# A change to a kernel

A Trainium2 kernel in Tile for eight cores. Each change is traced through the code before it is run; then its result is given, and at the end why.

## The inputs

From the reference program:

~~~python
kernel_name = 'mk_seq_postln_d1_jaxref_r4_73cf97'
~~~

The reference program's inputs, by name, type and shape, before any split over the cores:

~~~text
L0_attn_hidden_states: bfloat16 [2, 1024, 512]
L0_attn_Wq: bfloat16 [512, 2048]
L0_attn_Wk: bfloat16 [512, 2048]
L0_attn_Wv: bfloat16 [512, 2048]
L0_attn_Wo: bfloat16 [2048, 512]
L0_ffn_w_router: bfloat16 [512]
L0_ffn_wq: bfloat16 [512, 2048]
L0_ffn_bq: bfloat16 [2048]
L0_ffn_wk: bfloat16 [512, 1024]
L0_ffn_bk: bfloat16 [1024]
L0_ffn_wv: bfloat16 [512, 1024]
L0_ffn_bv: bfloat16 [1024]
L0_ffn_wo: bfloat16 [2048, 512]
L0_ffn_w_gate: bfloat16 [512, 2048]
L0_ffn_w_up: bfloat16 [512, 2048]
L0_ffn_w_down: bfloat16 [2048, 512]
L0_ffn_ln1_w: bfloat16 [512]
L0_ffn_ln2_w: bfloat16 [512]
~~~

## The kernel

This version passes the check below.

~~~python
import numpy as np
import concourse.bass as bass
from concourse import mybir
BF = mybir.dt.bfloat16
F16 = mybir.dt.float16
F32 = mybir.dt.float32
U32 = mybir.dt.uint32
ACT = mybir.ActivationFunctionType
ALU = mybir.AluOpType
AX = mybir.AxisListType
ALL = ("core_a", "core_b", "hbm")
def input_shard_spec():
    return {
        "L0_attn_Wq": (None, ALL),
        "L0_attn_Wk": (None, ALL),
        "L0_attn_Wv": (None, ALL),
        "L0_ffn_wq": (None, ALL),
        "L0_ffn_bq": (ALL,),
        "L0_ffn_wk": (None, ALL),
        "L0_ffn_bk": (ALL,),
        "L0_ffn_wv": (None, ALL),
        "L0_ffn_bv": (ALL,),
    }
def _tables():
    pos = np.arange(1024, dtype=np.float32)
    inv = (1.0 / 10000.0 ** (np.arange(0, 128, 2, dtype=np.float32) / np.float32(128))).astype(np.float32)
    ang = (pos[:, None] * inv[None, :]).astype(np.float32)
    cs = np.concatenate([np.cos(ang)] * 2 + [np.sin(ang)] * 2, axis=1).reshape(8, 128, 256)
    tok = (np.arange(8)[:, None, None] * 128 + np.arange(128)[None, :, None] + np.array([0, 1024])[None, None, :])
    r, q = np.arange(8)[:, None], np.arange(8)[None, :]
    thr = np.where(q < r, 1e-37, np.where(q == r, -3e38, 0.0)).astype(np.float32)
    thr = np.broadcast_to(thr[:, None, :], (8, 128, 8)).copy()
    own = np.where(np.arange(128)[:, None] < np.arange(128)[None, :], 1e-37, 0.0)
    return cs.astype(np.float16), tok.astype(np.float16), thr, own
def kernel(tc, ins, outs):
    import ml_dtypes
    nc = tc.nc
    out = outs[0]
    x = ins["L0_attn_hidden_states"]
    G8 = [list(range(8))]
    SC = 128.0 ** -0.5
    cs_np, tok_np, thr_np, own_np = _tables()
    cs_d = nc.inline_tensor(cs_np, name="cs_table")
    tok_d = nc.inline_tensor(tok_np, name="tok_table")
    thr_d = nc.inline_tensor(thr_np, name="thr_table")
    thro_d = nc.inline_tensor(own_np.astype(ml_dtypes.bfloat16), name="own_table")
    eye = np.eye(128, dtype=np.float32)
    eyeb_d = nc.inline_tensor(eye.astype(ml_dtypes.bfloat16), name="eye_bf")
    eyeh_d = nc.inline_tensor(eye.astype(np.float16), name="eye_h")
    eyef_d = nc.inline_tensor(eye, name="eye_f")
    iota_d = nc.inline_tensor(np.broadcast_to(np.arange(128, dtype=np.float16), (128, 128)).copy(), name="iota_f")
    corner = np.zeros((128, 384), np.float32)
    corner[64:, 0:64] = -1e30
    corner[:64, 320:384] = -1e30
    corner_d = nc.inline_tensor(corner.astype(ml_dtypes.bfloat16), name="corner")
    neg_d = nc.inline_tensor((eye * -1e30).astype(ml_dtypes.bfloat16), name="neg_eye")
    selm = np.zeros((128, 2, 128), np.float16)
    selm[0, 0, :] = 1.0
    selm[1:3, 1, :] = 1.0
    selm_d = nc.inline_tensor(selm, name="selm")
    nc.scalar.preload_act_table_set("natural_log_exp_and_others")
    with tc.sbuf_pool(name="w", bufs=1) as wp, tc.psum_pool(name="ps", bufs=2) as pp:
        pid = nc.sync.partition_id()
        def load(shape, dt, name, src, eng=None):
            t = wp.tile(shape, dt, name=name)
            (eng or nc.sync).dma_start(out=t[:], in_=src)
            return t
        idle = wp.tile([128, 512], BF, name="idle", tag="to0")
        nc.vector.memset(idle[:], 0.0)
        xx = wp.tile([128, 8192], BF, name="xx", tag="big")
        x0 = xx[:, 0:4096].rearrange("p (t d) -> p t d", d=512)
        xT0 = xx[:, 4096:8192].rearrange("p (k t) -> p k t", t=1024)
        x0v = x[0, :, :].rearrange("(t p) d -> p t d", p=128)
        nc.sync.dma_start(out=x0[:, 0:2, :], in_=x0v[:, 0:2, :])
        eyeb = load([128, 128], BF, "eyeb", eyeb_d[:, :])
        wqkv = [wp.tile([128, 4, 256], BF, name=f"w{nm}_sb") for nm in "qkv"]
        def loadw(i, eng):
            nm = ("L0_attn_Wq", "L0_attn_Wk", "L0_attn_Wv")[i]
            eng.dma_start(out=wqkv[i][:], in_=ins[nm].rearrange("(k p) n -> p k n", p=128))
        nc.sync.dma_start(out=x0[:, 2:4, :], in_=x0v[:, 2:4, :])
        loadw(0, nc.sync)
        loadw(1, nc.sync)
        nc.sync.dma_start(out=x0[:, 4:6, :], in_=x0v[:, 4:6, :])
        nc.sync.dma_start(out=x0[:, 6:8, :], in_=x0v[:, 6:8, :])
        loadw(2, nc.sync)
        cornerb = load([128, 384], BF, "cornerb", corner_d[:, :])
        nege = load([128, 128], BF, "nege", neg_d[:, :])
        eyeh = load([128, 128], F16, "eyeh", eyeh_d[:, :])
        xr = load([128, 2, 512], BF, "xr", x[:, bass.ds(pid * 128, 128), :].rearrange("b p d -> p b d"))
        cst = load([128, 256], F16, "cst", cs_d[bass.ds(pid, 1), :, :].rearrange("a p d -> (a p) d"))
        tok = load([128, 2], F16, "tok", tok_d[bass.ds(pid, 1), :, :].rearrange("a p d -> (a p) d"))
        wo_sb = wp.tile([128, 16, 512], BF, name="wo_sb")
        thr = load([128, 8], F32, "thr", thr_d[bass.ds(pid, 1), :, :].rearrange("a p r -> (a p) r"))
        thro = load([128, 128], BF, "thro", thro_d[:, :])
        eyef = load([128, 128], F32, "eyef", eyef_d[:, :])
        iota = load([128, 128], F16, "iota", iota_d[:, :])
        selt = load([128, 2, 128], F16, "selt", selm_d[:, :, :])
        wr = load([128, 512], BF, "wr", ins["L0_ffn_w_router"][:].partition_broadcast(128))
        ln_bf = wp.tile([128, 2, 4], BF, name="ln_bf")
        nc.sync.dma_start(out=ln_bf[:, 0, :], in_=ins["L0_ffn_ln1_w"].rearrange("(k p) -> p k", p=128))
        nc.sync.dma_start(out=ln_bf[:, 1, :], in_=ins["L0_ffn_ln2_w"].rearrange("(k p) -> p k", p=128))
        fin_w = wp.tile([128, 4, 512], BF, name="fin_w", tag="t4")
        nc.sync.dma_start(out=fin_w[:, :, 0:256], in_=ins["L0_ffn_wq"].rearrange("(k p) n -> p k n", p=128))
        nc.sync.dma_start(out=fin_w[:, :, 256:384], in_=ins["L0_ffn_wk"].rearrange("(k p) n -> p k n", p=128))
        nc.sync.dma_start(out=fin_w[:, :, 384:512], in_=ins["L0_ffn_wv"].rearrange("(k p) n -> p k n", p=128))
        bias_r = wp.tile([1, 384], BF, name="bias_r")
        nc.sync.dma_start(out=bias_r[:, 0:256], in_=ins["L0_ffn_bq"][:].unsqueeze(0))
        nc.sync.dma_start(out=bias_r[:, 256:384], in_=ins["L0_ffn_bk"][:].unsqueeze(0))
        bv_bf = wp.tile([128, 1], BF, name="bv_bf")
        nc.sync.dma_start(out=bv_bf[:], in_=ins["L0_ffn_bv"].rearrange("(h p) -> p h", p=128))
        fwo_sb = wp.tile([128, 16, 512], BF, name="fwo_sb")
        wg_sb = wp.tile([128, 4, 2048], BF, name="wg_sb")
        wd_sb = wp.tile([128, 16, 512], BF, name="wd_sb")
        def pieces(dst, nm, pat):
            src = ins[nm].rearrange(pat, p=128)
            n = dst.shape[1] // 4
            return [(dst[:, n * i : n * (i + 1), :], src[:, n * i : n * (i + 1), :]) for i in range(4)]
        bulk = pieces(wo_sb, "L0_attn_Wo", "(h p) n -> p h n") + pieces(fwo_sb, "L0_ffn_wo", "(h p) n -> p h n")
        bulk += pieces(wg_sb, "L0_ffn_w_gate", "(k p) n -> p k n") + pieces(wd_sb, "L0_ffn_w_down", "(h p) n -> p h n")
        def wait_for(d, inst):
            tc.add_manual_dep(
                d.ins,
                inst.ins.name,
                mybir.DependencyInfo(mybir.DependencyClass.Sync, mybir.DependencyReason.DATA),
                reason="bulk transfers leave the queues free for the exchanges",
            )
        def load_after(inst, n):
            for _ in range(n):
                dst, src = bulk.pop(0)
                wait_for(nc.sync.dma_start(out=dst, in_=src), inst)
        def behind(inst, prev):
            if prev is not None:
                tc.add_manual_dep(
                    inst.ins,
                    prev.ins.name,
                    mybir.DependencyInfo(mybir.DependencyClass.NoSync, mybir.DependencyReason.DATA),
                    reason="issue order",
                )
        ones_f = wp.tile([128, 128], F32, name="ones_f")
        nc.gpsimd.memset(ones_f[:], 1.0)
        ones_h = wp.tile([128, 1], F16, name="ones_h")
        nc.gpsimd.memset(ones_h[:], 1.0)
        mean_h = wp.tile([128, 128], F16, name="mean_h")
        nc.gpsimd.memset(mean_h[:], 1.0 / 512.0)
        eps5 = wp.tile([128, 1], F32, name="eps5")
        nc.gpsimd.memset(eps5[:], 1e-5)
        epsq = wp.tile([128, 1], F32, name="epsq")
        nc.gpsimd.memset(epsq[:], 0.25e-5)
        eps6 = wp.tile([128, 1], F32, name="eps6")
        nc.gpsimd.memset(eps6[:], 1e-6)
        ext = wp.tile([128, 2, 128], F16, name="ext")
        nc.gpsimd.memset(ext[:], 0.0)
        nc.gpsimd.tensor_copy(ext[:, :, 0], tok[:])
        ln_f = wp.tile([128, 2, 4], F32, name="ln_f")
        nc.gpsimd.tensor_copy(ln_f[:], ln_bf[:])
        bv_f = wp.tile([128, 1], F32, name="bv_f")
        nc.gpsimd.tensor_copy(bv_f[:], bv_bf[:])
        w7 = wp.tile([128, 4, 640], F16, name="w7")
        lnq = wp.tile([128, 4], F32, name="lnq")
        nc.gpsimd.tensor_scalar_mul(lnq[:], ln_f[:, 0, :], SC)
        for k in range(4):
            nc.gpsimd.tensor_scalar_mul(w7[:, k, 0:256], fin_w[:, k, 0:256], lnq[:, k : k + 1])
            nc.gpsimd.tensor_scalar_mul(w7[:, k, 256:384], fin_w[:, k, 256:384], ln_f[:, 0, k : k + 1])
            nc.gpsimd.tensor_scalar_mul(w7[:, k, 512:640], fin_w[:, k, 384:512], ln_f[:, 0, k : k + 1])
        nc.gpsimd.tensor_scalar_mul(w7[:, :, 384:448], w7[:, :, 320:384], -1.0)
        nc.gpsimd.tensor_copy(w7[:, :, 448:512], w7[:, :, 256:320])
        brow = wp.tile([128, 512], F16, name="brow")
        nc.gpsimd.memset(brow[:], 0.0)
        nc.gpsimd.tensor_scalar_mul(brow[0:1, 0:256], bias_r[:, 0:256], SC)
        nc.gpsimd.tensor_copy(brow[0:1, 256:384], bias_r[:, 256:384])
        nc.gpsimd.tensor_scalar_mul(brow[0:1, 384:448], brow[0:1, 320:384], -1.0)
        nc.gpsimd.tensor_copy(brow[0:1, 448:512], brow[0:1, 256:320])
        wsum = wp.tile([128, 1], F32, name="wsum")
        minus = wp.tile([128, 1], F16, name="minus")
        nc.gpsimd.tensor_scalar_mul(minus[:], eyeh[:, 0:1], -1.0)
        xT1 = wp.tile([128, 8, 4, 128], BF, name="xT1")
        rh = [[wp.tile([128, 8, 128], F16, name=f"rh{b}{h}") for h in range(2)] for b in range(2)]
        sall = [wp.tile([128, 8, 1], F32, name=f"sall{b}") for b in range(2)]
        rx = [wp.tile([128, 8, 64], F16, name=f"rx{b}") for b in range(2)]
        rxe = [wp.tile([128, 8, 48], F16, name=f"rxe{b}") for b in range(2)]
        hall = [wp.tile([128, 8, 64], F16, name=f"hall{b}") for b in range(2)]
        call = [wp.tile([128, 8, 96], F16, name=f"call{b}") for b in range(2)]
        ra = wp.tile([128, 8, 2, 2, 16], F16, name="ra")
        tall = [wp.tile([128, 8, 512], BF, name=f"tall{b}") for b in range(2)]
        fin_all = wp.tile([128, 2, 512], BF, name="fin_all")
        idx_all = wp.tile([128, 2], F32, name="idx_all")
        def ps(tag, shape, dt=F32):
            return pp.tile(shape, dt, name=f"ps_{tag}", tag=tag)
        shared = [xT1[:], fin_all[:], idx_all[:], ra[:]]
        for b in range(2):
            shared += [rh[b][0][:], rh[b][1][:], sall[b][:], rx[b][:], rxe[b][:], hall[b][:], call[b][:], tall[b][:]]
        with tc.collective(replica_groups=G8, shared_outs=shared, sems=20) as cc:
            sems = list(cc.sems)
            order = tc.manual_schedule(engines={mybir.EngineType.PE, mybir.EngineType.DVE, mybir.EngineType.Activation})
            order.__enter__()
            def exchange(dst, src, **kw):
                s = sems.pop()
                n = cc.remote_dma_broadcast_einops(dst, src, remote_sem=s, **kw)
                sent = cc.last_trigger
                cc.wait_inc(s, n, acquire=[dst])
                return sent
            def allgather(dst, src, pat="R p f -> S p R f", **kw):
                return exchange(dst, src, repeat=pat, **kw)
            def alltoall(dst, src):
                return exchange(dst, src, rearrange="R p S f -> S p R f")
            def xpose(t):
                pt = ps("A" if t % 2 else "B", [128, 4, 128], BF)
                for k in range(4):
                    nc.tensor.transpose(pt[:, k, :], x0[:, t, k * 128 : (k + 1) * 128], eyeb[:])
                if t % 2:
                    nc.scalar.activation(xT0[:, :, t * 128 : (t + 1) * 128], pt[:], ACT.Copy)
                else:
                    nc.vector.tensor_copy(xT0[:, :, t * 128 : (t + 1) * 128], pt[:])
            QT = [[wp.tile([128, 1024], F16, name=f"QT{b}{h}", tag=f"QT{h}") for h in range(2)] for b in range(2)]
            KT = [[wp.tile([128, 1024], F16, name=f"KT{b}{h}", tag=f"KT{h}") for h in range(2)] for b in range(2)]
            V = [wp.tile([128, 8, 256], F16, name=f"V{b}") for b in range(2)]
            def xcols(b, k, t0, t1):
                if b == 0:
                    return xT0[:, k, t0 * 128 : t1 * 128]
                return xT1[:, t0:t1, k, :] if t1 - t0 > 1 else xT1[:, t0, k, :]
            def proj(dst, w_sb, b, h, scale, c, gate=None):
                pq = ps("A", [128, 512])
                for k in range(4):
                    m = nc.tensor.matmul(pq[:], w_sb[:, k, h * 128 : (h + 1) * 128], xcols(b, k, 4 * c, 4 * c + 4), start=(k == 0), stop=(k == 3))
                    if k == 0:
                        behind(m, gate)
                nc.scalar.activation(dst[:, c * 512 : (c + 1) * 512], pq[:], ACT.Copy, scale=scale)
            def projV(b, t2, gate=None):
                pv = ps("A", [128, 2, 256])
                for u in range(2):
                    for k in range(4):
                        t = 2 * t2 + u
                        m = nc.tensor.matmul(pv[:, u, :], xcols(b, k, t, t + 1), wqkv[2][:, k, :], start=(k == 0), stop=(k == 3))
                        if u == 0 and k == 0:
                            behind(m, gate)
                nc.scalar.activation(V[b][:, 2 * t2 : 2 * t2 + 2, :], pv[:], ACT.Copy)
            def warm(n, tag="A", cols=512, src=None):
                w = ps(tag, [128, 512])
                src = wo_sb[:, 0, :] if src is None else src
                for _ in range(n):
                    nc.tensor.matmul(w[:, 0:cols], src[:, 0:128], src[:, 0:cols], start=True, stop=True)
            class Pair:
                pass
            def scores(b, h, i0):
                o = Pair()
                o.b, o.h, o.i0, o.rng, o.p, o.sm = b, h, i0, [], [], []
                banks = []
                for i in (i0, i0 + 1):
                    lo, hi = max(0, i - 1), min(7, i + 1)
                    n = hi - lo + 1
                    off = lo - (i - 1)
                    o.rng.append((i, lo, n, off))
                    s = ps("S", [128, 384])
                    banks.append(s)
                    a, e = off * 128, (off + n) * 128
                    nc.tensor.matmul(s[:, a:e], QT[b][h][:, i * 128 : (i + 1) * 128], KT[b][h][:, lo * 128 : (hi + 1) * 128], start=True, stop=True)
                for (i, lo, n, off), s in zip(o.rng, banks):
                    a, e = off * 128, (off + n) * 128
                    nmx = wp.tile([128, 1], F32, name="nmx", bufs=4)
                    sn = wp.tile([128, 384], F32, name="sn", bufs=3)
                    nc.vector.tensor_tensor_reduce(sn[:, a:e], s[:, a:e], cornerb[:, a:e], -1.0, 3e38, ALU.add, ALU.min, nmx[:])
                    p = wp.tile([128, 384], F16, name="p", bufs=4)
                    sm = wp.tile([128, 1], F32, name="sm", bufs=4)
                    nc.scalar.activation(p[:, a:e], sn[:, a:e], ACT.Exp, bias=nmx[:], scale=-1.0, accum_out=sm[:])
                    o.p.append(p)
                    o.sm.append(sm)
                return o
            def normalise(o):
                for (i, lo, n, off), p, sm in zip(o.rng, o.p, o.sm):
                    a, e = off * 128, (off + n) * 128
                    rs = wp.tile([128, 1], F32, name="rs", bufs=4)
                    nc.vector.reciprocal(rs[:], sm[:])
                    nc.vector.tensor_scalar_mul(p[:, a:e], p[:, a:e], rs[:])
            def transposes(o):
                o.tp = ps("T", [128, 2, 384], F16)
                for (i, lo, n, off), p in zip(o.rng, o.p):
                    for c in range(n):
                        c0 = (off + c) * 128
                        o.last = nc.tensor.transpose(o.tp[:, i - o.i0, c0 : c0 + 128], p[:, c0 : c0 + 128], eyeh[:])
            def probs(o, eng):
                o.pT = wp.tile([128, 768], F16, name="pT", bufs=3)
                a = o.rng[0][3] * 128
                e = 384 + (o.rng[1][3] + o.rng[1][2]) * 128
                tpf = o.tp[:].rearrange("p u f -> p (u f)")
                if eng == "both":
                    nc.vector.tensor_copy(o.pT[:, a:384], tpf[:, a:384])
                    nc.scalar.activation(o.pT[:, 384:e], tpf[:, 384:e], ACT.Copy)
                elif eng == "dve":
                    nc.vector.tensor_copy(o.pT[:, a:e], tpf[:, a:e])
                else:
                    nc.scalar.activation(o.pT[:, a:e], tpf[:, a:e], ACT.Copy)
            def values(o, av):
                for i, lo, n, off in o.rng:
                    for c in range(n):
                        c0 = (i - o.i0) * 384 + (off + c) * 128
                        nc.tensor.matmul(av[:, (i % 4) * 128 : (i % 4 + 1) * 128], V[o.b][:, lo + c, o.h * 128 : (o.h + 1) * 128], o.pT[:, c0 : c0 + 128], start=(c == 0), stop=(c == n - 1))
            def Q(b, h, c):
                return lambda: proj(QT[b][h], wqkv[0], b, h, SC, c)
            def K(b, h, c):
                return lambda: proj(KT[b][h], wqkv[1], b, h, 1.0, c)
            def Vp(b, t2):
                return lambda: projV(b, t2)
            z = [wp.tile([128, 512], F16, name=f"z{b}") for b in range(2)]
            cr = [wp.tile([128, 1], F32, name=f"cr{b}") for b in range(2)]
            sc = [wp.tile([128, 1], F32, name=f"sc{b}") for b in range(2)]
            xsT = wp.tile([128, 4, 2, 16], F32, name="xsT")
            hown = wp.tile([128, 2, 64], F16, name="hown")
            cow = wp.tile([128, 2, 6, 16], F16, name="cow")
            qx = [wp.tile([128, 2, 2, 128], F16, name=f"qx{b}") for b in range(2)]
            kx = [wp.tile([128, 2, 2, 128], F16, name=f"kx{b}") for b in range(2)]
            ga = wp.tile([128, 8, 2, 2, 16], F16, name="ga")
            fv = [wp.tile([128, 128], F16, name=f"fv{b}") for b in range(2)]
            Y = [None, None]
            def wo_part(b, h, g0=0, g1=8):
                if h == 0 and g0 == 0:
                    Y[b] = ps("A", [128, 512])
                    nc.tensor.matmul(Y[b][:], eyeb[:], xr[:, b, :], start=True, stop=False)
                for g in range(g0, g1):
                    m = nc.tensor.matmul(Y[b][:], rh[b][h][:, g, :], wo_sb[:, 2 * g + h, :], start=False, stop=(h == 1 and g == 7))
                return m
            lnst = {}
            def score_stats(b):
                y = Y[b]
                st = wp.tile([128, 6], F32, name="st")
                mv = wp.tile([128, 2], F32, name="mv", bufs=2)
                nc.vector.bn_stats(st[:], y[:])
                nc.vector.bn_aggr(mv[:], st[:])
                rstd = wp.tile([128, 1], F32, name="rstd", bufs=2)
                nc.scalar.activation(rstd[:], mv[:, 1:2], ACT.Ln, bias=eps5[:])
                nc.scalar.activation(rstd[:], rstd[:], ACT.Exp, scale=-0.5)
                lnst[b] = mv, rstd
            def score_send(b):
                y, (mv, rstd) = Y[b], lnst[b]
                yw = wp.tile([128, 1], F32, name="yw")
                junk = wp.tile([128, 512], BF, name="junk", tag="sn", bufs=3)
                nc.vector.scalar_tensor_tensor(junk[:], y[:], 1.0, wr[:], ALU.mult, ALU.mult, accum_out=yw[:])
                t0 = wp.tile([128, 1], F32, name="t0")
                nc.vector.tensor_scalar(t0[:], mv[:, 0:1], wsum[:], yw[:], ALU.mult, ALU.subtract)
                nc.vector.scalar_tensor_tensor(sc[b][:], t0[:], -1.0, rstd[:], ALU.mult, ALU.mult)
                allgather(sall[b][:], sc[b][:])
            def score_rows(b):
                y, (mv, rstd) = Y[b], lnst[b]
                nmr = wp.tile([128, 1], F32, name="nmr")
                nc.vector.scalar_tensor_tensor(nmr[:], mv[:, 0:1], -1.0, rstd[:], ALU.mult, ALU.mult)
                nc.scalar.activation(z[b][:], y[:], ACT.Identity, bias=nmr[:], scale=rstd[:])
                nc.vector.tensor_copy(ext[:, b, 1:2], sc[b][:])
                nc.vector.tensor_sub(ext[:, b, 2:3], sc[b][:], ext[:, b, 1:2])
                nc.vector.tensor_scalar(cr[b][:], mv[:, 1:2], rstd[:], rstd[:], ALU.mult, ALU.mult)
                nc.scalar.activation(cr[b][:], cr[b][:], ACT.Ln, bias=epsq[:])
                nc.scalar.activation(cr[b][:], cr[b][:], ACT.Exp, scale=-0.5)
            tos = {}
            def make_rows(b):
                tos[b] = wp.tile([128, 512], BF, name="to", tag=f"to{b}")
                nc.scalar.activation(tos[b][:], z[b][:], ACT.Copy, scale=cr[b][:])
            def spread_rows(b):
                return allgather(tall[b][:], tos[b][:])
            def store_rows(b, inst):
                d = nc.sync.dma_start(out=out[b, :, :].rearrange("(r p) f -> p r f", p=128), in_=tall[b][:])
                wait_for(d, inst)
            srs = [wp.tile([128, 128], F32, name=f"srs{b}", tag="srs") for b in range(2)]
            gms = {}
            POOL_R = (6, 7)
            dgs = {}
            def own_diag(b):
                dgs[b] = wp.tile([128, 128], F32, name="dg", tag="sn", bufs=3)
                nc.vector.tensor_scalar_mul(dgs[b][:], eyef[:], sc[b][:])
            def own_row(b):
                srow = ps("B", [128, 128])
                nc.tensor.matmul(srow[:], ones_f[:], dgs[b][:], start=True, stop=True)
                nc.scalar.activation(srs[b][:], srow[:], ACT.Copy)
            def compare(b):
                gms[b] = wp.tile([128, 9, 128], F16, name="gm", tag="t4") if b == 0 else gms[0]
                gm = gms[b]
                nc.vector.scalar_tensor_tensor(gm[:, 8, :], srs[b][:], sc[b][:], thro[:], ALU.subtract, ALU.is_lt)
                for r in range(8):
                    eng = nc.gpsimd if r in POOL_R else nc.vector
                    gms["last"] = eng.tensor_scalar(gm[:, r, :], srs[b][:], sall[b][:, r, :], thr[:, r : r + 1], ALU.subtract, ALU.is_lt)
            sel = wp.tile([128, 128], F16, name="sel")
            def rank(b):
                rk = ps("B", [128, 1])
                for n, r in enumerate((8, 0, 1, 2, 3, 4, 5, 6, 7)):
                    nc.tensor.matmul(rk[:], gms[b][:, r, :], ones_h[:], start=(n == 0), stop=(n == 8))
                nc.vector.tensor_scalar(sel[:], iota[:], rk[:], None, ALU.is_equal)
            gxt = {}
            def gather_x(b):
                gxt[b] = gx_t = wp.tile([128, 896], F16, name="gx", tag=f"KT{b}")
                gx = gx_t[:, 0:512].rearrange("p (s k c) -> p s k c", s=8, k=4)
                for u in range(2):
                    g = ps("T", [128, 2, 128])
                    for k in (0, 1):
                        nc.tensor.matmul(g[:, k, :], z[b][:, (2 * u + k) * 128 : (2 * u + k + 1) * 128], sel[:], start=True, stop=True)
                    gv = g[:].rearrange("p k (s c) -> p s k c", c=16)
                    if u == 0 or b == 0:
                        nc.scalar.activation(gx[:, :, 2 * u : 2 * u + 2, :], gv, ACT.Copy)
                    else:
                        nc.vector.tensor_copy(gx[:, :, 2:4, :], gv)
                return alltoall(rx[b][:], gx.rearrange("p s k c -> p s (k c)"))
            def gather_e(b):
                ge = gxt[b][:, 512:896].rearrange("p (s k c) -> p s k c", s=8, k=3)
                g = ps("T", [128, 3, 128])
                for k, lhs in enumerate((ext[:, b, :], cst[:, 0:128], cst[:, 128:256])):
                    nc.tensor.matmul(g[:, k, :], lhs, sel[:], start=True, stop=True)
                gv = g[:].rearrange("p k (s c) -> p s k c", c=16)
                if b == 0:
                    nc.scalar.activation(ge, gv, ACT.Copy)
                else:
                    nc.vector.tensor_copy(ge, gv)
                alltoall(rxe[b][:], ge.rearrange("p s k c -> p s (k c)"))
            sqs = {}
            def own_slots(b):
                xs = ps("A", [128, 64])
                for r in range(8):
                    nc.tensor.matmul(xs[:], eyeh[:], rx[b][:, r, :], start=(r == 0), stop=(r == 7))
                nc.scalar.activation(hown[:, b, :], xs[:], ACT.Copy)
                allgather(hall[b][:], hown[:, b, :])
                sqs[b] = wp.tile([128, 64], F16, name="sqo")
                nc.scalar.activation(sqs[b][:], xs[:], ACT.Square)
            def own_rows(b):
                ms = ps("T", [128, 16])
                for k in range(4):
                    nc.tensor.matmul(ms[:], mean_h[:], sqs[b][:, k * 16 : (k + 1) * 16], start=(k == 0), stop=(k == 3))
                lnm = wp.tile([128, 16], F32, name="lnm")
                nc.scalar.activation(lnm[:], ms[:], ACT.Ln, bias=eps6[:])
                xe = ps("T", [128, 48])
                for r in range(8):
                    nc.tensor.matmul(xe[:], eyeh[:], rxe[b][:, r, :], start=(r == 0), stop=(r == 7))
                co = cow[:, b]
                rro = wp.tile([128, 16], F32, name="rro")
                nc.vector.tensor_copy(co[:, 5, :], xe[:, 0:16])
                nc.scalar.activation(rro[:], lnm[:], ACT.Exp, scale=-0.5)
                nc.scalar.activation(co[:, 3, :], lnm[:], ACT.Exp, scale=0.5)
                nc.scalar.activation(co[:, 4, :], lnm[:], ACT.Exp, scale=-0.5)
                nc.vector.tensor_mul(co[:, 0:2, :], xe[:, 16:48].rearrange("p (j c) -> p j c", c=16), rro[:].unsqueeze(1).broadcast_to([128, 2, 16]))
                nc.vector.scalar_tensor_tensor(co[:, 2, :], xe[:, 16:32], -1.0, rro[:], ALU.mult, ALU.mult)
                allgather(call[b][:], co.rearrange("p j c -> p (j c)"))
            mk = [wp.tile([128, 128], BF, name=f"mk{b}") for b in range(2)]
            class Qkv:
                def __init__(self, b):
                    self.b, self.H, self.C = b, hall[b], call[b]
                    self.nk = 128 * (b + 1)
                    self.res, self.rs, self.pT = {}, {}, {}
                def project(self, i0, i1):
                    if i0 == 0:
                        self.pq = ps("A" if self.b else "S", [128, 4, 128])
                    for i in range(i0, i1):
                        for k in range(4):
                            nc.tensor.matmul(self.pq[:, i, :], w7[:, k, i * 128 : (i + 1) * 128], self.H[:, :, k * 16 : (k + 1) * 16], start=(i == 0 and k == 0), stop=False)
                def start(self):
                    self.hT = wp.tile([128, 4, 128], F16, name="hT", bufs=2)
                    self.eT = wp.tile([128, 2, 128], F16, name="eT", bufs=2)
                    nc.scalar.activation(self.hT[:].rearrange("p k (r c) -> p k r c", c=16), self.H[:].rearrange("p r (k c) -> p k r c", c=16), ACT.Copy)
                def tokens(self, prev):
                    behind(nc.gpsimd.tensor_copy(self.eT[:].rearrange("p j (r c) -> p j r c", c=16), self.C[:, :, 64:96].rearrange("p r (j c) -> p j r c", c=16)), prev)
                def keys(self):
                    b = self.b
                    nc.tensor.matmul(pkey[:, b * 128 : (b + 1) * 128], selt[:, 0, :], self.eT[:, 1, :], start=True, stop=True)
                    nc.tensor.matmul(pkey[:, 256 + 2 * b : 257 + 2 * b], self.eT[:, 1, :], minus[:], start=True, stop=True)
                    nc.tensor.matmul(pkey[:, 257 + 2 * b : 258 + 2 * b], self.eT[:, 0, :], eyeh[:, 0:1], start=True, stop=True)
                def mask(self):
                    b = self.b
                    nc.scalar.activation(mk[b][:], pkey[:, b * 128 : (b + 1) * 128], ACT.Relu, bias=col[:, 2 * b : 2 * b + 1])
                def bias(self):
                    for i in range(4):
                        nc.tensor.matmul(self.pq[:, i, :], brow[:, i * 128 : (i + 1) * 128], self.C[:, :, 48:64], start=False, stop=(i == 3))
                def vals(self):
                    for k in range(4):
                        nc.tensor.matmul(pv[:, self.b, :], self.hT[:, k, :], w7[:, k, 512:640], start=(k == 0), stop=(k == 3))
                def vals_out(self):
                    nc.scalar.activation(fv[self.b][:], pv[:, self.b, :], ACT.Copy, scale=col[:, 2 * self.b + 1 : 2 * self.b + 2])
                def rope(self):
                    b = self.b
                    pk = self.pq[:, 2:4, :].rearrange("p i (r c) -> p i r c", c=16)
                    for j in range(2):
                        cs = self.C[:, :, j * 16 : (j + 2) * 16].rearrange("p r (j c) -> p j r c", c=16)
                        nc.vector.tensor_mul(kx[b][:, j].rearrange("p i (r c) -> p i r c", c=16), pk, cs)
                    cs = self.C[:, :, 0:32].rearrange("p r (j c) -> p j r c", c=16)
                    for h in range(2):
                        q = self.pq[:, h, :].rearrange("p (r c) -> p r c", c=16).unsqueeze(1).broadcast_to([128, 2, 8, 16])
                        nc.vector.tensor_mul(qx[b][:, h].rearrange("p j (r c) -> p j r c", c=16), q, cs)
                def score(self, h):
                    b, nk = self.b, self.nk
                    s = ps("A" if b else "S", [128, 256])
                    o = b * 128
                    for j in range(2):
                        for u in range(2):
                            nc.tensor.matmul(s[:, o : o + 128], qx[b][:, h, j, :], kx[b][:, j, u, :], start=(j == 0 and u == 0), stop=False)
                    if b == 1:
                        for j in range(2):
                            for u in range(2):
                                nc.tensor.matmul(s[:, 0:128], qx[b][:, h, j, :], kx[0][:, j, u, :], start=False, stop=False)
                    nc.tensor.matmul(s[:, o : o + 128], nege[:], mk[b][:], start=False, stop=True)
                    nmx = wp.tile([128, 1], F32, name="fnmx", bufs=4)
                    nc.vector.tensor_reduce(nmx[:], s[:, 0:nk], axis=AX.X, op=ALU.max, negate=True)
                    p = wp.tile([128, 256], F16, name="fp", bufs=4)
                    sm = wp.tile([128, 1], F32, name="fsm", bufs=4)
                    nc.scalar.activation(p[:, 0:nk], s[:, 0:nk], ACT.Exp, bias=nmx[:], accum_out=sm[:])
                    self.res[h] = (p, sm)
                def inverse(self, h):
                    self.rs[h] = wp.tile([128, 1], F32, name="frs", bufs=4)
                    nc.vector.reciprocal(self.rs[h][:], self.res[h][1][:])
                def norm(self, h):
                    p, sm = self.res[h]
                    nc.vector.tensor_scalar_mul(p[:, 0 : self.nk], p[:, 0 : self.nk], self.rs[h][:])
                def turn(self, h0, h1, eng):
                    b, nk = self.b, self.nk
                    tp = ps("T", [128, (h1 - h0) * nk], F16)
                    self.pT[h0] = wp.tile([128, 256], F16, name="fpT", bufs=4)
                    for c in range(b + 1):
                        for h in range(h0, h1):
                            o = (c * (h1 - h0) + h - h0) * 128
                            nc.tensor.transpose(tp[:, o : o + 128], self.res[h][0][:, c * 128 : (c + 1) * 128], eyeh[:])
                    if eng == "act":
                        nc.scalar.activation(self.pT[h0][:], tp[:], ACT.Copy)
                    else:
                        nc.vector.tensor_copy(self.pT[h0][:], tp[:])
                def av(self, h0, h1, tag, eng):
                    b, n = self.b, (h1 - h0) * 128
                    av = ps(tag, [128, n])
                    for c in range(b + 1):
                        nc.tensor.matmul(av[:], fv[c][:], self.pT[h0][:, c * n : (c + 1) * n], start=(c == 0), stop=(c == b))
                    gv = ga[:, :, b, h0:h1, :]
                    avv = av[:].rearrange("p (h s c) -> p s h c", s=8, c=16)
                    if eng == "act":
                        nc.scalar.activation(gv, avv, ACT.Identity, bias=bv_f[:])
                    else:
                        nc.vector.tensor_scalar_add(gv, avv, bv_f[:])
            slots = [(b, h, i0) for b in range(2) for h in range(2) for i0 in (0, 2, 4, 6)]
            warm(11, "S", 256, idle[:])
            for t in range(4):
                xpose(t)
            warm(3, "S", 256, idle[:])
            Q(0, 0, 0)()
            K(0, 0, 0)()
            for t in range(4, 8):
                xpose(t)
            o = {0: scores(*slots[0])}
            Q(0, 0, 1)()
            K(0, 0, 1)()
            normalise(o[0])
            pt = ps("T", [128, 4, 128], BF)
            for k in range(4):
                nc.tensor.transpose(pt[:, k, :], xr[:, 1, k * 128 : (k + 1) * 128], eyeb[:])
            xT1o = wp.tile([128, 512], BF, name="xT1o", tag="to0")
            ev = nc.vector.tensor_copy(xT1o[:], pt[:].rearrange("p k t -> p (k t)"))
            allgather(xT1[:].rearrange("p r k t -> p r (k t)"), xT1o[:])
            load_after(ev, 2)
            fill = [
                [Vp(0, 0), Vp(0, 1)],
                [Vp(0, 2), Q(0, 1, 0)],
                [K(0, 1, 0), Vp(0, 3)],
                [K(0, 1, 1), Q(0, 1, 1)],
                [Q(1, 0, 0)],
                [K(1, 0, 0)],
                [K(1, 0, 1), Vp(1, 0)],
                [Vp(1, 1), Q(1, 0, 1)],
                [Q(1, 1, 0)],
                [Vp(1, 2), K(1, 1, 0)],
                [Vp(1, 3), K(1, 1, 1)],
                [Q(1, 1, 1)],
                [lambda: wo_part(0, 0, 0, 4)],
                [lambda: wo_part(0, 0, 4, 8)],
                [lambda: wo_part(1, 0, 0, 4)],
                [lambda: wo_part(1, 0, 4, 8)],
            ]
            nload = [2, 2, 2, 1, 1, 2, 2, 1, 0, 2, 2, 1, 0, 0, 0, 0]
            state = {}
            def finish_values(m):
                b, h, i0 = slots[m]
                if i0 == 0:
                    state["aT"] = wp.tile([128, 8, 128], F16, name="aT", bufs=2)
                if i0 % 4 == 0:
                    state["av"] = ps("B", [128, 512])
                values(o[m], state["av"])
            def evac_values(m):
                b, h, i0 = slots[m]
                if i0 % 4 == 2:
                    q4 = (i0 // 4) * 4
                    avv = state["av"][:].rearrange("p (a f) -> p a f", f=128)
                    if m >= 9:
                        nc.vector.tensor_copy(state["aT"][:, q4 : q4 + 2, :], avv[:, 0:2, :])
                        nc.scalar.activation(state["aT"][:, q4 + 2 : q4 + 4, :], avv[:, 2:4, :], ACT.Copy)
                    else:
                        nc.vector.tensor_copy(state["aT"][:, q4 : q4 + 4, :], avv)
                if i0 == 6:
                    alltoall(rh[b][h][:], state["aT"][:])
            for n in range(16):
                if n < 15:
                    o[n + 1] = scores(*slots[n + 1])
                fs = fill[n]
                fs[0]()
                if n > 0:
                    finish_values(n - 1)
                transposes(o[n])
                if n > 0:
                    evac_values(n - 1)
                probs(o[n], "both" if n >= 10 else "dve" if n % 2 else "act")
                if n < 15:
                    normalise(o[n + 1])
                if n == 4:
                    wu_t = wp.tile([128, 8192], BF, name="wu_t", tag="big")
                    wu_sb = wu_t[:].rearrange("p (k n) -> p k n", k=4)
                    bulk.extend(pieces(wu_sb, "L0_ffn_w_up", "(k p) n -> p k n"))
                if n == 6:
                    nc.vector.reduce_sum(wsum[:], wr[:], axis=AX.X)
                for fn in fs[1:]:
                    fn()
                if n == 15:
                    finish_values(15)
                    evac_values(15)
                load_after(o[n].last, nload[n])
            assert not bulk
            wo_part(0, 1)
            score_stats(0)
            wo_part(1, 1)
            score_send(0)
            own_diag(0)
            score_stats(1)
            score_rows(0)
            score_send(1)
            own_diag(1)
            own_row(0)
            compare(0)
            rank(0)
            warm(8, "S")
            own_row(1)
            score_rows(1)
            compare(1)
            behind(gather_x(0), gms["last"])
            warm(6, "S")
            gather_e(0)
            rank(1)
            make_rows(0)
            warm(2, "S")
            gather_x(1)
            gather_e(1)
            own_slots(0)
            make_rows(1)
            warm(3, "S")
            own_rows(0)
            warm(2, "S", 256)
            q0 = Qkv(0)
            q1 = Qkv(1)
            own_slots(1)
            q0.start()
            q0.project(0, 1)
            own_rows(1)
            q0.project(1, 4)
            q0.bias()
            q1.start()
            q1.project(0, 4)
            q1.bias()
            q0.rope()
            sent = spread_rows(0)
            sent = spread_rows(1)
            q0.tokens(sent)
            q1.tokens(sent)
            for b in range(2):
                behind(nc.gpsimd.tensor_copy(xsT[:, :, b, :], hown[:, b, :].rearrange("p (k c) -> p k c", c=16)), sent)
            pkey = ps("T", [128, 260])
            col = wp.tile([128, 4], F32, name="col")
            q0.keys()
            q1.keys()
            nc.scalar.activation(col[:], pkey[:, 256:260], ACT.Copy)
            q0.mask()
            q1.mask()
            pv = ps("B", [128, 2, 128])
            q0.vals()
            q1.vals()
            q0.vals_out()
            q1.vals_out()
            q1.rope()
            q0.score(0)
            q0.score(1)
            q1.score(0)
            q0.inverse(0)
            q1.score(1)
            q0.norm(0)
            q0.inverse(1)
            q1.inverse(0)
            q0.norm(1)
            q1.norm(0)
            q1.inverse(1)
            q0.turn(0, 2, "dve")
            q1.norm(1)
            q1.turn(0, 1, "act")
            q0.av(0, 2, "B", "act")
            q1.turn(1, 2, "dve")
            q1.av(0, 1, "B", "act")
            q1.av(1, 2, "S", "dve")
            alltoall(ra[:].rearrange("p r b h c -> p r (b h c)"), ga[:].rearrange("p s b h c -> p s (b h c)"))
            ix = ps("T", [16, 2])
            for b in range(2):
                nc.tensor.matmul(ix[:, b : b + 1], cow[:, b, 5, :], eyeh[:, 0:1], start=True, stop=True)
            ixs = wp.tile([16, 2], F32, name="ixs")
            nc.scalar.activation(ixs[:], ix[:], ACT.Copy)
            allgather(idx_all[:], ixs[:], "R p f -> S (R p) f")
            gs = ps("T", [128, 2, 16])
            nc.tensor.matmul(gs[:], selt[:, 1, :], cow[:, :, 5, :], start=True, stop=True)
            gt = wp.tile([128, 32], F32, name="gt")
            nc.scalar.activation(gt[:], gs[:].rearrange("p b c -> p (b c)"), ACT.Exp, scale=-1.0)
            warm(6, "S", 256)
            nc.vector.tensor_scalar_add(gt[:], gt[:], 1.0)
            nc.vector.reciprocal(gt[:], gt[:])
            idx_u = wp.tile([128, 2], U32, name="idx_u")
            nc.vector.tensor_copy(idx_u[:], idx_all[:])
            xsf = xsT[:].rearrange("p k b c -> p k (b c)")
            xo = ps("B", [128, 4, 2, 16])
            nc.tensor.matmul(xo[:], eyeh[:], hown[:].rearrange("p b (k c) -> p k b c", c=16), start=True, stop=False)
            for k in range(4):
                for hh in range(16):
                    m = nc.tensor.matmul(xo[:, k], fwo_sb[:, hh, k * 128 : (k + 1) * 128], ra[:, hh // 2, :, hh % 2, :], start=False, stop=(k == 3 and hh == 15))
            for b in range(2):
                store_rows(b, m)
            warm(2, "S", 256)
            xof = xo[:].rearrange("p k b c -> p k (b c)")
            h2 = wp.tile([128, 4, 32], F16, name="h2")
            nc.vector.tensor_mul(h2[:], xof, ln_f[:, 1, :].unsqueeze(2).broadcast_to([128, 4, 32]))
            sq2 = wp.tile([128, 4, 32], F16, name="sq2")
            nc.scalar.activation(sq2[:], xof, ACT.Square)
            hm = wp.tile([128, 16, 32], F16, name="hm")
            pgu, sg = {}, {}
            def gate_up(q, c0=0, c1=8):
                if c0 == 0:
                    pgu[q] = ps("A" if q % 2 else "S", [128, 8, 32])
                for c in range(c0, c1):
                    w = wg_sb if c < 4 else wu_sb
                    col = (4 * q + c % 4) * 128
                    for k in range(4):
                        nc.tensor.matmul(pgu[q][:, c, :], w[:, k, col : col + 128], h2[:, k, :], start=(k == 0), stop=(k == 3))
            def silu(q):
                gu = wp.tile([128, 4, 32], F32, name="gu", bufs=2)
                nc.vector.tensor_mul(gu[:], pgu[q][:, 0:4, :], rr2[:].unsqueeze(1).broadcast_to([128, 4, 32]))
                sg[q] = wp.tile([128, 4, 32], F32, name="sg", bufs=2)
                nc.scalar.activation(sg[q][:], gu[:], ACT.Silu)
            def product(q):
                nc.vector.tensor_mul(hm[:, 4 * q : 4 * q + 4, :], sg[q][:], pgu[q][:, 4:8, :])
            for q in range(4):
                if q == 0:
                    gate_up(0, 0, 3)
                    ms2 = ps("T", [128, 32])
                    for k in range(4):
                        nc.tensor.matmul(ms2[:], mean_h[:], sq2[:, k, :], start=(k == 0), stop=(k == 3))
                    rr2 = wp.tile([128, 32], F32, name="rr2")
                    nc.scalar.activation(rr2[:], ms2[:], ACT.Ln, bias=eps6[:])
                    nc.scalar.activation(rr2[:], rr2[:], ACT.Exp, scale=-0.5)
                    nc.scalar.preload_act_table_set("silu_and_others")
                    xd = wp.tile([128, 4, 32], F32, name="xd")
                    nc.vector.tensor_sub(xd[:], xof, xsf)
                    nc.vector.tensor_mul(xd[:], xd[:], gt[:].unsqueeze(1).broadcast_to([128, 4, 32]))
                    xg = wp.tile([128, 4, 32], F16, name="xg")
                    nc.vector.scalar_tensor_tensor(xg[:], xsf, 2.0, xd[:], ALU.mult, ALU.add)
                    gate_up(0, 3, 8)
                else:
                    gate_up(q)
                silu(q)
                if q > 0:
                    product(q - 1)
            product(3)
            nc.scalar.preload_act_table_set("natural_log_exp_and_others")
            dn = [ps("B", [128, 2, 32]) for _ in range(2)]
            for q in range(4):
                for k in range(4):
                    for c in range(4 * q, 4 * q + 4):
                        nc.tensor.matmul(dn[k // 2][:, k % 2, :], wd_sb[:, c, k * 128 : (k + 1) * 128], hm[:, c, :], start=(c == 0 and k % 2 == 0), stop=(c == 15 and k % 2 == 1))
            gr = wp.tile([128, 32], F32, name="gr")
            nc.vector.tensor_mul(gr[:], gt[:], rr2[:])
            fp = [ps("T", [32, 2, 128]) for _ in range(2)]
            for k in range(4):
                nc.tensor.matmul(fp[k // 2][:, k % 2, :], xg[:, k, :], eyeh[:], start=(k % 2 == 0), stop=False)
            fT = wp.tile([128, 4, 32], F16, name="fT", tag="sel")
            for u in range(2):
                nc.vector.tensor_mul(fT[:, 2 * u : 2 * u + 2, :], dn[u][:], gr[:].unsqueeze(1).broadcast_to([128, 2, 32]))
                for k in range(2 * u, 2 * u + 2):
                    nc.tensor.matmul(fp[u][:, k % 2, :], fT[:, k, :], eyeh[:], start=False, stop=(k % 2 == 1))
            fst = wp.tile([32, 2, 6], F32, name="fst")
            fmv = wp.tile([32, 2], F32, name="fmv")
            for u in range(2):
                nc.vector.bn_stats(fst[:, u, :], fp[u][:].rearrange("p k f -> p (k f)"))
            nc.vector.bn_aggr(fmv[:], fst[:])
            frs = wp.tile([32, 1], F32, name="frstd")
            nc.scalar.activation(frs[:], fmv[:, 1:2], ACT.Ln, bias=eps5[0:32, :])
            nc.scalar.activation(frs[:], frs[:], ACT.Exp, scale=-0.5)
            fob = wp.tile([32, 512], BF, name="fob")
            fnm = wp.tile([32, 1], F32, name="fnm")
            nc.vector.scalar_tensor_tensor(fnm[:], fmv[:, 0:1], -1.0, frs[:], ALU.mult, ALU.mult)
            nc.scalar.activation(fob[:, 256:512], fp[1][:].rearrange("p k f -> p (k f)"), ACT.Identity, bias=fnm[:], scale=frs[:])
            nc.vector.tensor_scalar(fob[:, 0:256], fp[0][:].rearrange("p k f -> p (k f)"), fmv[:, 0:1], frs[:], ALU.subtract, ALU.mult)
            allgather(fin_all[:], fob[:], "R (b p) f -> S (R p) b f", sizes={"b": 2, "p": 16})
            of = out[:, :, :].rearrange("b t f -> (b t) f")
            puts = [
                nc.gpsimd.indirect_dma_start(out=of, out_offset=bass.IndirectOffsetOnAxis(ap=idx_u[:, b : b + 1], axis=0), in_=fin_all[:, b, :], in_offset=None)
                for b in range(2)
            ]
            order.__exit__(None, None, None)
            tc.declare_no_dep(puts[1].ins, puts[0].ins, reason="the row numbers of the two batches are disjoint")
~~~

## The check

Each version is built for the chip and then run in the instruction-level simulator with its race detector on. The run must end, and the outputs must be finite and agree with the reference within bounds. A version can fail by a data race, a semaphore race, a deadlock, NaN or inf, wrong values, a read of memory that it has not written, or a refusal by the build. The simulator fills memory that was never written with NaN and refuses most reads of bytes that still belong to an earlier tile. Tile gives a tile its slot at its first write; tiles of one tag take their slots in the order in which the code first writes them, while other ready work may be reordered; a deadlock over slots is found when the kernel is built.

## Change 1, to the kernel above

~~~diff
--- before.py
+++ after.py
@@ -337,16 +337,16 @@
                 t0 = wp.tile([128, 1], F32, name="t0")
                 nc.vector.tensor_scalar(t0[:], mv[:, 0:1], wsum[:], yw[:], ALU.mult, ALU.subtract)
                 nc.vector.scalar_tensor_tensor(sc[b][:], t0[:], -1.0, rstd[:], ALU.mult, ALU.mult)
-                allgather(sall[b][:], sc[b][:])
+                return allgather(sall[b][:], sc[b][:])
             def score_rows(b):
                 y, (mv, rstd) = Y[b], lnst[b]
-                nmr = wp.tile([128, 1], F32, name="nmr")
+                nmr = wp.tile([128, 1], F32, name="nmr", bufs=2)
                 nc.vector.scalar_tensor_tensor(nmr[:], mv[:, 0:1], -1.0, rstd[:], ALU.mult, ALU.mult)
                 nc.scalar.activation(z[b][:], y[:], ACT.Identity, bias=nmr[:], scale=rstd[:])
-                nc.vector.tensor_copy(ext[:, b, 1:2], sc[b][:])
-                nc.vector.tensor_sub(ext[:, b, 2:3], sc[b][:], ext[:, b, 1:2])
-                nc.vector.tensor_scalar(cr[b][:], mv[:, 1:2], rstd[:], rstd[:], ALU.mult, ALU.mult)
-                nc.scalar.activation(cr[b][:], cr[b][:], ACT.Ln, bias=epsq[:])
+                nc.scalar.activation(ext[:, b, 1:2], sc[b][:], ACT.Copy)
+                nc.scalar.activation(ext[:, b, 2:3], ext[:, b, 1:2], ACT.Identity, bias=sc[b][:], scale=-1.0)
+                nc.scalar.activation(cr[b][:], mv[:, 1:2], ACT.Copy, scale=rstd[:])
+                nc.scalar.activation(cr[b][:], cr[b][:], ACT.Ln, bias=epsq[:], scale=rstd[:])
                 nc.scalar.activation(cr[b][:], cr[b][:], ACT.Exp, scale=-0.5)
             tos = {}
             def make_rows(b):
@@ -358,28 +358,26 @@
                 d = nc.sync.dma_start(out=out[b, :, :].rearrange("(r p) f -> p r f", p=128), in_=tall[b][:])
                 wait_for(d, inst)
             srs = [wp.tile([128, 128], F32, name=f"srs{b}", tag="srs") for b in range(2)]
-            gms = {}
-            POOL_R = (6, 7)
             dgs = {}
             def own_diag(b):
                 dgs[b] = wp.tile([128, 128], F32, name="dg", tag="sn", bufs=3)
-                nc.vector.tensor_scalar_mul(dgs[b][:], eyef[:], sc[b][:])
+                nc.scalar.activation(dgs[b][:], eyef[:], ACT.Copy, scale=sc[b][:])
             def own_row(b):
                 srow = ps("B", [128, 128])
                 nc.tensor.matmul(srow[:], ones_f[:], dgs[b][:], start=True, stop=True)
                 nc.scalar.activation(srs[b][:], srow[:], ACT.Copy)
-            def compare(b):
-                gms[b] = wp.tile([128, 9, 128], F16, name="gm", tag="t4") if b == 0 else gms[0]
-                gm = gms[b]
-                nc.vector.scalar_tensor_tensor(gm[:, 8, :], srs[b][:], sc[b][:], thro[:], ALU.subtract, ALU.is_lt)
-                for r in range(8):
-                    eng = nc.gpsimd if r in POOL_R else nc.vector
-                    gms["last"] = eng.tensor_scalar(gm[:, r, :], srs[b][:], sall[b][:, r, :], thr[:, r : r + 1], ALU.subtract, ALU.is_lt)
+            gm = [wp.tile([128, 9, 128], F16, name=f"gm{b}", tag=("t4", "aT")[b], bufs=b + 1) for b in range(2)]
+            def compare_own(b):
+                nc.vector.scalar_tensor_tensor(gm[b][:, 8, :], srs[b][:], sc[b][:], thro[:], ALU.subtract, ALU.is_lt)
+            def compare(b, eng, rs):
+                for r in rs:
+                    m = eng.tensor_scalar(gm[b][:, r, :], srs[b][:], sall[b][:, r, :], thr[:, r : r + 1], ALU.subtract, ALU.is_lt)
+                return m
             sel = wp.tile([128, 128], F16, name="sel")
             def rank(b):
                 rk = ps("B", [128, 1])
                 for n, r in enumerate((8, 0, 1, 2, 3, 4, 5, 6, 7)):
-                    nc.tensor.matmul(rk[:], gms[b][:, r, :], ones_h[:], start=(n == 0), stop=(n == 8))
+                    nc.tensor.matmul(rk[:], gm[b][:, r, :], ones_h[:], start=(n == 0), stop=(n == 8))
                 nc.vector.tensor_scalar(sel[:], iota[:], rk[:], None, ALU.is_equal)
             gxt = {}
             def gather_x(b):
@@ -614,19 +612,26 @@
             wo_part(1, 1)
             score_send(0)
             own_diag(0)
+            own_row(0)
+            first = compare(0, nc.gpsimd, (4,))
+            warm(3, "S")
             score_stats(1)
+            compare_own(0)
+            sent = score_send(1)
+            behind(sent, first)
+            own_diag(1)
+            behind(compare(0, nc.gpsimd, (5,)), sent)
+            compare(0, nc.gpsimd, (6, 7))
+            last = compare(1, nc.gpsimd, (7,))
+            own_row(1)
             score_rows(0)
-            score_send(1)
-            own_diag(1)
-            own_row(0)
-            compare(0)
+            warm(4, "S")
+            compare(0, nc.vector, (0, 1, 2, 3))
+            compare_own(1)
+            score_rows(1)
             rank(0)
-            warm(8, "S")
-            own_row(1)
-            score_rows(1)
-            compare(1)
-            behind(gather_x(0), gms["last"])
-            warm(6, "S")
+            compare(1, nc.vector, (0, 1, 2, 3, 4, 5, 6))
+            behind(gather_x(0), last)
             gather_e(0)
             rank(1)
             make_rows(0)
~~~

### Trace

1. The diff, hunk by hunk.
 - `score_send` returns the trigger of its `allgather`. No buffer changes.
 - `score_rows`: `nmr` gets `bufs=2`. Writes of `ext[:, b, 1:2]`, `ext[:, b, 2:3]` and the first `cr[b]` move from VectorE to ScalarE, with rstd now applied in two steps.
 - `own_diag` moves to ScalarE (`dgs[b]`, tag `sn`).
 - `gms` is replaced by a list `gm`: `gm[0]` in tag `t4`, `gm[1]` in tag `aT` with two buffers. `compare` is split into `compare_own(b)` and `compare(b, eng, rs)`. `rank` reads `gm[b]`.
 - The main sequence is reordered: GpSimd takes r = 4..7 for batch 0 and r = 7 for batch 1, VectorE the rest. `srs[0]`, `srs[1]` (one tag `srs`, pool `bufs=1`), `sall`, the PSUM tags `B` and `S`, and three `behind` edges are involved.

2. ScalarE operands. `nc.scalar.activation(ext[:, b, 2:3], ext[:, b, 1:2], ACT.Identity, bias=sc[b][:], scale=-1.0)` computes sc − fp16(sc), the same residue as the removed subtraction. The Trainium skill's ScalarE page gives out = func(scale·in + bias), with scale and bias as immediates or [128,1] pointer operands. `ACT.Copy, scale=rstd[:]` and then `ACT.Ln, bias=epsq[:], scale=rstd[:]` give var·rstd·rstd + 0.25e-5 inside the log, equal to the old value up to rounding. `sc[b]` is written by `score_send(b)` before `score_rows(b)` for both batches: send(0) and send(1) both precede `score_rows(0)`. Closed.

3. `own_diag` as `ACT.Copy` with `scale=sc[b][:]` multiplies row p of the identity by sc[p], the same diagonal as before. The operands are SBUF fp32. Tag `sn` has three buffers. By then the score tiles are consumed; junk(0), dg(0), junk(1), dg(1) follow, and their readers (`own_row`'s matmul, none for junk) come soon after. dg(1) takes a slot whose former holder is finished. Closed.

4. `gm` slots. `gm[0]` is 9·128·2 = 2304 bytes in `t4`, whose first tile `fin_w` has 4·512·2 = 4096 bytes and is read only by the early GpSimd scalings. `gm[1]` is 2304 bytes in `aT`, whose tiles have 2048 bytes; the tag grows by 2·256 = 512 bytes. The `tile()` calls come before the four `aT` tiles are made, but the slot is given at first write, and `gm[1]` is first written after the fourth `aT`. The fifth holder takes the slot of the third `aT`, which frees after the exchange of batch 1, head 0. No later `aT` exists to wait on it. Closed.

5. Coverage of `gm`. Batch 0: GpSimd 4; 5; 6 and 7; VectorE 0..3; `compare_own(0)` writes slot 8. All nine exist before `rank(0)`. Batch 1: GpSimd 7, VectorE 0..6, own 8, all before `rank(1)`. The coverage is full, and no index is written twice. What each comparison reads is a separate question, taken next.

6. Readers and writers of `srs`, in code order:
 - `own_row(0)`: ScalarE writes `srs[0]`.
 - `first = compare(0, nc.gpsimd, (4,))` reads `srs[0]`.
 - `compare_own(0)` reads `srs[0]`.
 - GpSimd r = 5, then 6 and 7, read `srs[0]`.
 - `last = compare(1, nc.gpsimd, (7,))` reads `srs[1]`.
 - `own_row(1)`: `nc.scalar.activation(srs[b][:], srow[:], ACT.Copy)` with b = 1 writes `srs[1]`.
 - `compare(0, nc.vector, (0, 1, 2, 3))` reads `srs[0]`.
 - `compare_own(1)` and VectorE r = 0..6 of batch 1 read `srs[1]`.
 The fifth entry stands ahead of the sixth. Does anything else write `srs[1]` earlier? A search for `srs[` finds the creation line, the write in `own_row`, and the reads in `compare_own` and `compare`. `own_row(1)` is called once, on the line after `last = ...`. So the GpSimd comparison of batch 1 is traced before its input has any writer.

7. Can Tile turn this round? Dependencies come from the access history in the order traced. A read traced before a write gets no read-after-write edge; the later write gets a write-after-read edge to it. So `own_row(1)`'s activation is ordered after the GpSimd comparison, the reverse of what the arithmetic needs. `behind(gather_x(0), last)` only places the exchange behind that comparison, and `behind(compare(0, nc.gpsimd, (5,)), sent)` concerns batch 0. No edge brings the write forward.

8. What bytes would it see? Tag `srs` has one slot, held by `srs[0]`. When `last` is traced, `srs[1]` has had no first write and so owns no slot. The bytes at that place are those `own_row(0)` left for `srs[0]`, which VectorE still reads for r = 0..3. `srs[1]` holds no value of its own in any order. The read is of a tile never written, over memory that carries the earlier tile's data. That is certain, as the order is fixed by the trace and not by timing.

9. A separate question: does `own_row(1)` deadlock on the slot? Its write of `srs[1]` waits for the release of `srs[0]`, which waits on `compare(0, nc.vector, (0, 1, 2, 3))`, placed later in the text but on VectorE. Before it VectorE has `score_send(1)`'s work and `nmr` of `score_rows(0)`, which needs `mv` and `rstd` of batch 0, made earlier. None of these needs a ScalarE instruction behind the blocked one. ScalarE stalls until the comparisons finish, then continues. With per-engine order there is no cycle; whether `manual_schedule` imposes more than that is not printed. `nmr` with two buffers lets the second mean scale be written without waiting on `z[0]`.

10. Remaining places. GpSimd comparisons use SBUF operands only, in line with the skill's rule that GpSimd cannot access PSUM. `behind(sent, first)` puts the second score trigger after the r = 4 comparison, which waits for `sall[0]`; that was already sent by every core in `score_send(0)`, so no core waits on something its peer issues later. `sall[1]` is filled by `score_send(1)`, traced before `last`, so that operand is sound. `sel` is one tile written by `rank(0)`, then by `rank(1)` after both gathers of batch 0, as before. PSUM tag `B` gets srow(0), srow(1), rk(0), rk(1) in turn, each read by the instruction after it.

11. Weighing. One fault stands: GpSimd r = 7 of batch 1 reads `srs[1]` before `own_row(1)`, its sole writer. It does not depend on the schedule. The other changes close. The forecast is a read of a tile with no written contents, in a slot that belongs to `srs[0]`; a refusal already at the build is the less likely form, and wrong ranks would follow only if the read were let through.

Verdict before the run: it reads memory that it has not written, or goes out of bounds (chance of passing: 4 in 100).

### Result

The version read memory that it had not written, or went out of bounds.

~~~text
concourse.bass_interp.WorkerFailure: Worker process crashed during simulation: 1 (exit code 1), 2 (exit code 1), 3 (exit code 1), 5 (exit code 1), 6 (exit code 1), 7 (exit code 1), 8 (exit code 1)
Worker 1 raised RuntimeError: Attempt to read data for sbuf tensor srs1_255 (id: 93) accessed memory that's potentially conflicting with
- srs0_254 (line 360, id: 92)
(The other workers' errors are in this exception's `raised`, and on stderr.)
~~~

## Trying a fix

Step 6 found this fault: `srs1_255` (id 93) is `srs[1]`, read by `last = compare(1, nc.gpsimd, (7,))` before `own_row(1)` writes it, and `srs0_254` (id 92) is `srs[0]`, holder of the tag's only slot. The read has to follow `own_row(1)`; swapping the two lines suffices.

~~~diff
--- before.py
+++ after.py
@@ -623,6 +623,6 @@
             behind(compare(0, nc.gpsimd, (5,)), sent)
             compare(0, nc.gpsimd, (6, 7))
+            own_row(1)
             last = compare(1, nc.gpsimd, (7,))
-            own_row(1)
             score_rows(0)
             warm(4, "S")
~~~

The GpSimd read now depends on the write of `srs[1]`, which waits for every reader of `srs[0]`. Those are GpSimd r = 4 to 7, `compare_own(0)` and VectorE r = 0 to 3; none needs the blocked ScalarE write, so no cycle appears. No space is added. The remaining risk is a slot deadlock if the manual order binds engines together, though the failing version already built with `own_row(1)` ahead of those VectorE reads. Chance of passing: 84 in 100.

The patched version passed the check.

The run confirms that tracing `own_row(1)` ahead of `last` cures the fault, and that the single `srs` slot gives no deadlock; the patched version was not run on a chip. What it gives up is an overlap: through that slot GpSimd's r = 7 of batch 1 now also waits for VectorE's r = 0 to 3 of batch 0. A second `srs` buffer would lift that wait.

## Why change 1 failed

The deciding rule is that Tile takes dependencies from the accesses in the order traced, so a read traced ahead of the tile's only write cannot wait for it. The rule against reading bytes of an earlier tile comes from the check; the missing writer comes from the code. Before the change, `own_row(1)` stood above all of `compare(1)`.

A chip would be harmed by the code's own order: column r = 7 of batch 1 would be compared with batch 0's scores or whatever lay there, which can give false ranks. Not run on a chip.

The trace in hindsight. The forecast was right, and by the real cause. Steps 6 to 8 decided it: the search for writers of `srs[1]`, the reversed dependency, and the shared slot.

Step 6 has one harmless slip: a search for `srs[` does not match the creation line, which reads `srs = [`; its list of writers and readers is right.

Step 9's answer fits both runs: a deadlock over slots is found at the build, the failing version got as far as the simulation, and the patched version, still with one slot for `srs`, passed. The first result settled the form of the failure: the simulator's refusal, not the build's.

To carry over. When a reordering hoists one engine's share of a comparison to an earlier place, check for every operand that its writer still stands above it, above all when the operand's tile shares a one-buffer tag with another batch's tile.
